# A change to a kernel

A Trainium2 kernel in Tile for eight cores. Each change is traced through the code before it is run; then its result is given, and at the end why.

## The inputs

From the reference program:

~~~python
kernel_name = 'mk_prb_d1_jaxref_r8_336b27'
_drawn_inputs = setup_float32
def setup_float32(seed: int=0):
    np.random.seed(seed)
    _w = jnp.asarray
    def _L0_attn_setup():
        import jax, jax.numpy as jnp
        import numpy as np
        EPS = 1e-06
        def _rmsnorm(x, scale):
            var = jnp.mean(jnp.square(x), axis=-1, keepdims=True)
            return x * jax.lax.rsqrt(var + EPS) * scale
        key = jax.random.key(0)
        ks = jax.random.split(key, 6)
        B, S, D, H, Dh = (2, 256, 128, 16, 64)
        x = jax.random.normal(ks[0], (B, S, D), dtype=jnp.float32)
        norm_scale = jnp.ones((D,), dtype=jnp.float32)
        wq = jax.random.normal(ks[1], (D, H, Dh), dtype=jnp.float32) / np.sqrt(D)
        wk = jax.random.normal(ks[2], (D, H, Dh), dtype=jnp.float32) / np.sqrt(D)
        wv = jax.random.normal(ks[3], (D, H, Dh), dtype=jnp.float32) / np.sqrt(D)
        w_out = jax.random.normal(ks[4], (H, Dh, D), dtype=jnp.float32) / np.sqrt(H * Dh)
        b_out = jnp.zeros((D,), dtype=jnp.float32)
        return {'x': x, 'norm_scale': norm_scale, 'wq': wq, 'wk': wk, 'wv': wv, 'w_out': w_out, 'b_out': b_out}
    _L0_attn_in = _L0_attn_setup()
    def _L0_ffn_setup():
        import jax, jax.numpy as jnp
        import numpy as np
        EMB, HID, E, TOPK = (128, 512, 8, 2)
        key = jax.random.key(0)
        ks = jax.random.split(key, 10)
        s = 0.02
        return {'x': jax.random.normal(ks[0], (4, 256, EMB), jnp.float32), 'rw1': s * jax.random.normal(ks[1], (EMB, HID), jnp.float32), 'rb1': jnp.zeros((HID,), jnp.float32), 'rw2': s * jax.random.normal(ks[2], (HID, E), jnp.float32), 'rb2': jnp.zeros((E,), jnp.float32), 'w1': s * jax.random.normal(ks[3], (E, EMB, HID), jnp.float32), 'b1': jnp.zeros((E, HID), jnp.float32), 'w2': s * jax.random.normal(ks[4], (E, HID, EMB), jnp.float32), 'b2': jnp.zeros((E, EMB), jnp.float32)}
    _L0_ffn_in = _L0_ffn_setup()
    _d = {'L0_attn_x': _L0_attn_in['x'], 'L0_attn_norm_scale': _L0_attn_in['norm_scale'], 'L0_attn_wq': _L0_attn_in['wq'], 'L0_attn_wk': _L0_attn_in['wk'], 'L0_attn_wv': _L0_attn_in['wv'], 'L0_attn_w_out': _L0_attn_in['w_out'], 'L0_attn_b_out': _L0_attn_in['b_out'], 'L0_ffn_rw1': _L0_ffn_in['rw1'], 'L0_ffn_rb1': _L0_ffn_in['rb1'], 'L0_ffn_rw2': _L0_ffn_in['rw2'], 'L0_ffn_rb2': _L0_ffn_in['rb2'], 'L0_ffn_w1': _L0_ffn_in['w1'], 'L0_ffn_b1': _L0_ffn_in['b1'], 'L0_ffn_w2': _L0_ffn_in['w2'], 'L0_ffn_b2': _L0_ffn_in['b2']}
    _x0 = _d['L0_attn_x']
    _d['L0_attn_x'] = jax.random.normal(jax.random.fold_in(jax.random.key(0), 1), (16, 512, 128), dtype=_x0.dtype)
    del _x0
    return _d
def setup_float32(seed=0):
    import zlib
    import numpy as np
    out = dict(_drawn_inputs(seed))
    spreads = {'L0_attn_norm_scale': (1.0, 0.2),
     'L0_attn_b_out': (0.0, 0.1),
     'L0_ffn_rb1': (0.0, 0.277),
     'L0_ffn_rb2': (0.0, 0.1),
     'L0_ffn_b1': (0.0, 0.46),
     'L0_ffn_b2': (0.0, 0.1)}
    factors = {}
    for name, (base, spread) in spreads.items():
        noise = np.random.default_rng([zlib.crc32(name.encode()), seed]).standard_normal(out[name].shape)
        drawn = base * np.exp(spread * noise) if base else spread * noise
        out[name] = jnp.asarray(drawn.astype(out[name].dtype))
    for name, factor in factors.items():
        out[name] = (out[name] * factor).astype(out[name].dtype)
    return out
def setup_inputs():
    return {k: jnp.asarray(v).astype(jnp.bfloat16) for k, v in setup_float32(0).items()}
~~~

## The kernel

This version passes the check below.

~~~python
import numpy as np
import ml_dtypes
from contextlib import ExitStack
import concourse.bass as bass
from concourse import mybir
from concourse.kernels.custom_comms.mesh import tile_mesh_allgather_device
F32 = mybir.dt.float32
BF = mybir.dt.bfloat16
ACT = mybir.ActivationFunctionType
ALU = mybir.AluOpType
ET = mybir.EngineType
GROUP = [list(range(8))]
def input_shard_spec():
    return {"L0_attn_x": (("core_a", "core_b", "hbm"), None, None)}
def const_table():
    ident = np.eye(128, dtype=np.float32)
    ones = np.ones((128, 32), np.float32)
    io = np.zeros((128, 8), np.float32)
    io[:] = np.arange(8)
    return np.concatenate([ident, ones, io], 1).astype(ml_dtypes.bfloat16)
def kernel(tc, ins, outs):
    nc = tc.nc
    out = outs[0]
    x = ins["L0_attn_x"]
    ct = const_table()
    ctab = nc.inline_tensor(ct, name="ctab")
    with ExitStack() as st:
        cp = st.enter_context(tc.sbuf_pool(name="consts", bufs=1))
        wp = st.enter_context(tc.sbuf_pool(name="work", bufs=2))
        pp = st.enter_context(tc.sbuf_pool(name="probs", bufs=4))
        ps = st.enter_context(tc.psum_pool(name="psS", bufs=3))
        pa = st.enter_context(tc.psum_pool(name="psA", bufs=2))
        dp = st.enter_context(tc.tile_pool(name="dram", bufs=2, space=bass.MemoryType.DRAM))
        def acc(shape=(128, 512), dt=F32):
            return pa.tile(list(shape), dt, tag="acc", name="acc")
        def stile(shape=(128, 2, 512), dt=F32):
            return ps.tile(list(shape), dt, tag="S", name="S")
        xs = cp.tile([128, 2, 4, 128], BF, name="xs")
        nc.sync.dma_start(out=xs[:, 0], in_=x[0].rearrange("(p j) d -> p j d", j=4))
        C = cp.tile([128, ct.shape[1]], BF, name="C")
        nc.scalar.dma_start(out=C[:], in_=ctab[:, :])
        nc.sync.dma_start(out=xs[:, 1], in_=x[1].rearrange("(p j) d -> p j d", j=4))
        ident = C[:, 0:128]
        ONE = C[:, 128:160]
        IO8 = C[:, 160:168]
        rw1 = cp.tile([128, 512], BF, name="rw1")
        nc.scalar.dma_start(out=rw1[:], in_=ins["L0_ffn_rw1"][:, :])
        nsc = cp.tile([128, 1], BF, name="nsc")
        nc.sync.dma_start(out=nsc[:], in_=ins["L0_attn_norm_scale"].rearrange("(p o) -> p o", o=1))
        rb1 = cp.tile([128, 4], BF, name="rb1")
        nc.scalar.dma_start(out=rb1[:], in_=ins["L0_ffn_rb1"].rearrange("(c p) -> p c", p=128))
        wq = cp.tile([128, 1024], BF, name="wq")
        wk = cp.tile([128, 1024], BF, name="wk")
        wv = cp.tile([128, 1024], BF, name="wv")
        nc.sync.dma_start(out=wk[:], in_=ins["L0_attn_wk"].rearrange("d h e -> d (h e)"))
        nc.sync.dma_start(out=wq[:], in_=ins["L0_attn_wq"].rearrange("d h e -> d (h e)"))
        nc.sync.dma_start(out=wv[:], in_=ins["L0_attn_wv"].rearrange("d h e -> d (h e)"))
        rw2 = cp.tile([128, 4, 8], BF, name="rw2")
        nc.sync.dma_start(out=rw2[:], in_=ins["L0_ffn_rw2"].rearrange("(c p) e -> p c e", p=128))
        rb2 = cp.tile([128, 8], BF, name="rb2")
        nc.sync.dma_start(out=rb2[:], in_=bass.AP(ins["L0_ffn_rb2"].tensor if hasattr(ins["L0_ffn_rb2"], "tensor") else ins["L0_ffn_rb2"], 0, [[0, 128], [1, 8]]))
        bo = cp.tile([128, 128], BF, name="bo")
        nc.sync.dma_start(out=bo[:], in_=bass.AP(ins["L0_attn_b_out"].tensor if hasattr(ins["L0_attn_b_out"], "tensor") else ins["L0_attn_b_out"], 0, [[0, 128], [1, 128]]))
        wo = cp.tile([128, 8, 128], BF, name="wo")
        nc.sync.dma_start(out=wo[:], in_=ins["L0_attn_w_out"].rearrange("(c h) e d -> (h e) c d", h=2))
        w1 = cp.tile([128, 8, 512], BF, name="w1")
        w2 = cp.tile([128, 8, 4, 128], BF, name="w2")
        b1 = cp.tile([128, 8, 4], BF, name="b1")
        B2X = cp.tile([128, 8, 128], BF, name="B2X")
        nc.gpsimd.memset(B2X[:], 0.0)
        neghalf = cp.tile([128, 16], F32, name="neghalf")
        nc.gpsimd.memset(neghalf[:], -0.5)
        nsf = cp.tile([128, 1], F32, name="nsf")
        nc.vector.tensor_copy(nsf[:], nsc[:])
        rb1f = cp.tile([128, 4], F32, name="rb1f")
        nc.vector.tensor_copy(rb1f[:], rb1[:])
        xnT = cp.tile([128, 2, 512], BF, name="xnT")
        hT = cp.tile([128, 2, 512], BF, name="hT")
        def layernorm(b):
            mv = wp.tile([128, 4, 2], F32, name="mv")
            for j in range(4):
                bs = wp.tile([128, 6], F32, name="bs")
                nc.vector.bn_stats(bs[:], xs[:, b, j])
                nc.vector.bn_aggr(mv[:, j], bs[:])
            vv = wp.tile([128, 2, 4], F32, name="vv")
            nc.vector.tensor_scalar(vv[:, 0], mv[:, :, 1], 1.0 + 1e-6, 1e-11, ALU.mult, ALU.add)
            nc.vector.tensor_scalar(vv[:, 1], mv[:, :, 1], 1e-5, None, ALU.add)
            rs = wp.tile([128, 2, 4], F32, name="rs")
            nc.gpsimd.tensor_tensor(rs[:, 0], vv[:, 0], neghalf[:, 0:4], ALU.pow)
            nc.gpsimd.tensor_tensor(rs[:, 1], vv[:, 1], neghalf[:, 0:4], ALU.pow)
            nb = wp.tile([128, 4], F32, name="nb")
            nc.vector.scalar_tensor_tensor(nb[:], mv[:, :, 0], -1.0, rs[:, 1], ALU.mult, ALU.mult)
            xn = wp.tile([128, 4, 128], BF, name="xn")
            hh = wp.tile([128, 4, 128], BF, name="hh")
            for j in range(4):
                nc.vector.tensor_scalar(hh[:, j], xs[:, b, j], mv[:, j, 0:1], rs[:, 0, j:j + 1], ALU.subtract, ALU.mult)
                nc.scalar.activation(xn[:, j], xs[:, b, j], ACT.Identity, scale=rs[:, 1, j:j + 1], bias=nb[:, j:j + 1])
            for which, (src, dst) in enumerate(((hh, hT), (xn, xnT))):
                t = acc((128, 512), BF)
                for j in range(4):
                    nc.tensor.transpose(t[:, j * 128:(j + 1) * 128], src[:, j], ident)
                if which == 0:
                    nc.vector.tensor_scalar(dst[:, b], t[:], nsf[:, 0:1], None, ALU.mult)
                else:
                    nc.vector.tensor_copy(dst[:, b], t[:])
        rh = cp.tile([128, 2, 4, 512], BF, name="rh")
        def router_up(b):
            for c2 in range(2):
                t = stile()
                for h in range(2):
                    c = c2 * 2 + h
                    nc.tensor.matmul(t[:, h], rw1[:, c * 128:(c + 1) * 128], xnT[:, b], start=True, stop=True)
                for h in range(2):
                    c = c2 * 2 + h
                    nc.scalar.activation(rh[:, b, c], t[:, h], ACT.Silu, bias=rb1f[:, c:c + 1])
        V = cp.tile([128, 8, 1024], BF, name="V")
        qT = cp.tile([128, 8, 1024], BF, name="qT")
        kT = cp.tile([128, 8, 1024], BF, name="kT")
        def proj_qk(n):
            b, pr = units[n]
            for w, dst in ((wk, kT), (wq, qT)):
                t = acc()
                nc.tensor.matmul(t[:], w[:, pr * 128:(pr + 1) * 128], hT[:, b], start=True, stop=True)
                nc.vector.tensor_copy(dst[:, pr, b * 512:(b + 1) * 512], t[:])
        def proj_v(b, j, half):
            t = acc()
            nc.tensor.matmul(t[:], hT[:, b, j * 128:(j + 1) * 128], wv[:, half * 512:(half + 1) * 512], start=True, stop=True)
            nc.vector.tensor_copy(V[:, b * 4 + j, half * 512:(half + 1) * 512], t[:])
        def scores(n, P, k0):
            b, pr = units[n]
            for kc in (k0, k0 + 1):
                S = stile()
                for a in range(2):
                    nc.tensor.matmul(S[:, a], kT[64 * a:64 * a + 64, pr, b * 512 + kc * 128:b * 512 + kc * 128 + 128],
                                     qT[64 * a:64 * a + 64, pr, b * 512:(b + 1) * 512], start=True, stop=True)
                nc.scalar.activation(P[:, kc], S[:], ACT.Exp, scale=0.125)
        Osb = cp.tile([128, 16, 512], BF, name="Osb")
        nv = cp.tile([128, 16, 512], BF, name="nv")
        def pv(n):
            b, pr = units[n]
            P = Pq[n]
            O = acc()
            for kc in range(4):
                for a in range(2):
                    h = 2 * pr + a
                    nc.tensor.matmul(O[64 * a:64 * a + 64], V[:, b * 4 + kc, h * 64:(h + 1) * 64], P[:, kc, a],
                                     start=(kc == 0), stop=(kc == 3))
            nc.vector.tensor_copy(Osb[:, n], O[:])
        def zsum(n):
            Z = acc()
            for kc in range(4):
                for q in range(4):
                    nc.tensor.matmul(Z[32 * q:32 * q + 32], ONE, Pq[n + q // 2][:, kc, q % 2],
                                     start=(kc == 0), stop=(kc == 3), tile_position=(0, 32 * q))
            Zs = wp.tile([128, 512], F32, name="Zs")
            for q in range(4):
                pass
            nc.vector.tensor_copy(Zs[:], Z[:])
            zc = wp.tile([64, 32], F32, name="zc")
            nc.sync.dma_start(out=zc[:], in_=Zs[0:128:32, :])
            rc = wp.tile([64, 32], F32, name="rc")
            nc.vector.reciprocal(rc[:], zc[:])
            rcb = wp.tile([64, 32], BF, name="rcb")
            nc.vector.tensor_copy(rcb[:], rc[:])
            D = dp.tile([4, 512], BF, name="D")
            nc.sync.dma_start(out=D[:, :].rearrange("r (p f) -> (r p) f", f=32), in_=rcb[:])
            RB = wp.tile([128, 2, 512], BF, name="RB")
            for a in range(2):
                src = D[a:4:2, :].rearrange("u (o f) -> o u f", o=1).to_broadcast((64, 2, 512))
                nc.sync.dma_start(out=RB[64 * a:64 * a + 64], in_=src)
            nc.vector.tensor_tensor(nv[:, n:n + 2], Osb[:, n:n + 2], RB[:], ALU.mult)
        units = [(b, pr) for b in range(2) for pr in range(8)]
        Pq = {}
        res = cp.tile([128, 2, 4, 128], F32, name="res")
        we = cp.tile([128, 8, 8], F32, name="we")
        weT = cp.tile([128, 128], BF, name="weT")
        layernorm(0)
        router_up(0)
        proj_qk(0)
        layernorm(1)
        router_up(1)
        proj_qk(1)
        nc.scalar.dma_start(out=w1[:], in_=ins["L0_ffn_w1"].rearrange("e d h -> d e h"))
        nc.scalar.dma_start(out=b1[:], in_=ins["L0_ffn_b1"].rearrange("e (c p) -> p e c", p=128))
        nc.scalar.dma_start(out=w2[:], in_=ins["L0_ffn_w2"].rearrange("e (c p) d -> p e c d", p=128))
        for t in range(8):
            nc.gpsimd.dma_start(out=B2X[t * 8:(t + 1) * 8, t], in_=ins["L0_ffn_b2"][:, :])
        b1f = cp.tile([128, 8, 4], F32, name="b1f")
        nc.gpsimd.tensor_copy(b1f[:], b1[:])
        for b in range(2):
            for j in range(4):
                nc.gpsimd.tensor_tensor(res[:, b, j], xs[:, b, j], bo[:], ALU.add)
        def router_down():
            t = acc((128, 8, 8))
            for b in range(2):
                for j in range(4):
                    for c in range(4):
                        nc.tensor.matmul(t[:, b * 4 + j], rh[:, b, c, j * 128:(j + 1) * 128], rw2[:, c], start=(c == 0), stop=(c == 3))
            lg = wp.tile([128, 8, 8], F32, name="lg")
            nc.vector.tensor_tensor(lg[:], t[:], rb2[:, None, :].to_broadcast((128, 8, 8)), ALU.add)
            m8 = wp.tile([128, 8, 8], F32, name="m8")
            i8 = wp.tile([128, 8, 8], mybir.dt.uint32, name="i8")
            for k in range(8):
                nc.vector.max(m8[:, k], lg[:, k])
                nc.vector.max_index(i8[:, k], m8[:, k], lg[:, k])
            i8f = wp.tile([128, 8, 2], F32, name="i8f")
            nc.vector.tensor_copy(i8f[:], i8[:, :, 0:2])
            dl = wp.tile([128, 8], F32, name="dl")
            nc.vector.tensor_tensor(dl[:], m8[:, :, 1], m8[:, :, 0], ALU.subtract)
            ex = wp.tile([128, 2, 8], F32, name="ex")
            nc.scalar.activation(ex[:, 1], dl[:], ACT.Exp)
            den = wp.tile([128, 8], F32, name="den")
            nc.vector.tensor_scalar(den[:], ex[:, 1], 1.0, None, ALU.add)
            nc.vector.reciprocal(ex[:, 0], den[:])
            nc.vector.tensor_tensor(ex[:, 1], ex[:, 1], ex[:, 0], ALU.mult)
            oh = wp.tile([128, 2, 8, 8], F32, name="oh")
            for k in range(2):
                nc.vector.tensor_tensor(oh[:, k], IO8[:, None, :].to_broadcast((128, 8, 8)), i8f[:, :, k:k + 1].to_broadcast((128, 8, 8)), ALU.is_equal)
                nc.vector.tensor_tensor(oh[:, k], oh[:, k], ex[:, k, :, None].to_broadcast((128, 8, 8)), ALU.mult)
            nc.vector.tensor_tensor(we[:], oh[:, 0], oh[:, 1], ALU.add)
            web = wp.tile([128, 128], BF, name="web")
            nc.vector.memset(web[:], 0.0)
            nc.vector.tensor_copy(web[:, 0:64], we[:].rearrange("p t e -> p (t e)"))
            tt = acc((128, 128), BF)
            nc.tensor.transpose(tt[:], web[:], ident)
            nc.vector.tensor_copy(weT[:], tt[:])
        def outproj(b):
            t = acc()
            for j in range(4):
                o = t[:, j * 128:(j + 1) * 128]
                for pr in range(8):
                    nc.tensor.matmul(o, nv[:, b * 8 + pr, j * 128:(j + 1) * 128], wo[:, pr], start=(pr == 0), stop=False)
                nc.tensor.matmul(o, weT[:], B2X[:, b * 4 + j], start=False, stop=True)
            nc.vector.tensor_tensor(res[:, b].rearrange("p j d -> p (j d)"), res[:, b].rearrange("p j d -> p (j d)"), t[:], ALU.add)
        vjobs = [(0, j, h) for h in range(2) for j in range(4)] + [(1, j, h) for h in range(2) for j in range(4)]
        for n in range(17):
            with tc.manual_schedule(engines={ET.PE, ET.Activation}):
                if n < 16:
                    Pq[n] = pp.tile([128, 4, 2, 512], BF, name="P")
                    scores(n, Pq[n], 0)
                if n == 0:
                    for _ in range(4):
                        proj_v(*vjobs.pop(0))
                if n >= 1:
                    pv(n - 1)
                if n < 16:
                    scores(n, Pq[n], 2)
                if n == 0:
                    router_down()
                if n + 2 < 16:
                    proj_qk(n + 2)
                if vjobs and n >= 1:
                    proj_v(*vjobs.pop(0))
                if n % 2 == 0 and n >= 2:
                    zsum(n - 2)
                if n == 11:
                    outproj(0)
        for e in range(8):
            for b in range(2):
                fh = wp.tile([128, 4, 512], BF, name="fh")
                for c2 in range(2):
                    t = stile()
                    for h in range(2):
                        c = c2 * 2 + h
                        nc.tensor.matmul(t[:, h], w1[:, e, c * 128:(c + 1) * 128], xnT[:, b], start=True, stop=True)
                    for h in range(2):
                        c = c2 * 2 + h
                        nc.scalar.activation(fh[:, c], t[:, h], ACT.Silu, bias=b1f[:, e, c:c + 1])
                y = acc()
                for j in range(4):
                    for c in range(4):
                        nc.tensor.matmul(y[:, j * 128:(j + 1) * 128], fh[:, c, j * 128:(j + 1) * 128], w2[:, e, c], start=(c == 0), stop=(c == 3))
                for j in range(4):
                    nc.vector.scalar_tensor_tensor(res[:, b, j], y[:, j * 128:(j + 1) * 128], we[:, b * 4 + j, e:e + 1], res[:, b, j], ALU.mult, ALU.add)
            if e == 0:
                outproj(1)
        for b in range(2):
            mine = cp.tile([128, 512], BF, name=f"mine{b}")
            nc.vector.tensor_copy(mine[:], res[:, b].rearrange("p j d -> p (j d)"))
            every = cp.tile([128, 8, 512], BF, name=f"every{b}")
            tile_mesh_allgather_device(tc, every[:], mine[:], "R p f -> S p R f", replica_groups=GROUP)
            nc.sync.dma_start(out=out[b:16:2].rearrange("R (p j) d -> p R (j d)", j=4), in_=every[:])
~~~

## The check

Each version is built for the chip and then run in the instruction-level simulator with its race detector on. The run must end, and the outputs must be finite and agree with the reference within bounds. A version can fail by a data race, a semaphore race, a deadlock, NaN or inf, wrong values, a read of memory that it has not written, or a refusal by the build. The simulator fills memory that was never written with NaN and refuses most reads of bytes that still belong to an earlier tile. Tile gives a tile its slot at its first write; tiles of one tag take their slots in the order in which the code first writes them, while other ready work may be reordered; a deadlock over slots is found when the kernel is built.

## Change 1, to the kernel above

~~~diff
--- before.py
+++ after.py
@@ -10,14 +10,20 @@
 ALU = mybir.AluOpType
 ET = mybir.EngineType
 GROUP = [list(range(8))]
+I32 = mybir.dt.int32
+NB = 23
 def input_shard_spec():
     return {"L0_attn_x": (("core_a", "core_b", "hbm"), None, None)}
 def const_table():
     ident = np.eye(128, dtype=np.float32)
-    ones = np.ones((128, 32), np.float32)
+    ones = np.ones((128, 128), np.float32)
     io = np.zeros((128, 8), np.float32)
     io[:] = np.arange(8)
-    return np.concatenate([ident, ones, io], 1).astype(ml_dtypes.bfloat16)
+    lower = np.triu(np.ones((128, 128), np.float32), 1)
+    kb = np.zeros((128, 24), np.float32)
+    kb[:] = 128 * np.arange(24)
+    row = np.arange(128, dtype=np.float32)[:, None]
+    return np.concatenate([ident, ones, io, lower, kb, row], 1).astype(ml_dtypes.bfloat16)
 def kernel(tc, ins, outs):
     nc = tc.nc
     out = outs[0]
@@ -31,6 +37,7 @@
         ps = st.enter_context(tc.psum_pool(name="psS", bufs=3))
         pa = st.enter_context(tc.psum_pool(name="psA", bufs=2))
         dp = st.enter_context(tc.tile_pool(name="dram", bufs=2, space=bass.MemoryType.DRAM))
+        dp1 = st.enter_context(tc.tile_pool(name="dram1", bufs=1, space=bass.MemoryType.DRAM))
         def acc(shape=(128, 512), dt=F32):
             return pa.tile(list(shape), dt, tag="acc", name="acc")
         def stile(shape=(128, 2, 512), dt=F32):
@@ -42,7 +49,11 @@
         nc.sync.dma_start(out=xs[:, 1], in_=x[1].rearrange("(p j) d -> p j d", j=4))
         ident = C[:, 0:128]
         ONE = C[:, 128:160]
-        IO8 = C[:, 160:168]
+        ONES = C[:, 128:256]
+        IO8 = C[:, 256:264]
+        LOW = C[:, 264:392]
+        KB = C[:, 392:392 + NB]
+        ROW = C[:, 416:417]
         rw1 = cp.tile([128, 512], BF, name="rw1")
         nc.scalar.dma_start(out=rw1[:], in_=ins["L0_ffn_rw1"][:, :])
         nsc = cp.tile([128, 1], BF, name="nsc")
@@ -63,9 +74,13 @@
         nc.sync.dma_start(out=bo[:], in_=bass.AP(ins["L0_attn_b_out"].tensor if hasattr(ins["L0_attn_b_out"], "tensor") else ins["L0_attn_b_out"], 0, [[0, 128], [1, 128]]))
         wo = cp.tile([128, 8, 128], BF, name="wo")
         nc.sync.dma_start(out=wo[:], in_=ins["L0_attn_w_out"].rearrange("(c h) e d -> (h e) c d", h=2))
-        w1 = cp.tile([128, 8, 512], BF, name="w1")
-        w2 = cp.tile([128, 8, 4, 128], BF, name="w2")
-        b1 = cp.tile([128, 8, 4], BF, name="b1")
+        B1P = cp.tile([128, 512], BF, name="B1P")
+        nc.gpsimd.memset(B1P[:], 0.0)
+        zero = cp.tile([128, NB * 128], BF, name="zero")
+        nc.gpsimd.memset(zero[:], 0.0)
+        xbuf = dp1.tile([NB * 128, 128], BF, name="xbuf")
+        ybuf = dp1.tile([NB * 128, 128], BF, name="ybuf")
+        nc.gpsimd.dma_start(out=xbuf[:, :].rearrange("(p k) d -> p (k d)", p=128), in_=zero[:])
         B2X = cp.tile([128, 8, 128], BF, name="B2X")
         nc.gpsimd.memset(B2X[:], 0.0)
         neghalf = cp.tile([128, 16], F32, name="neghalf")
@@ -76,7 +91,9 @@
         nc.vector.tensor_copy(rb1f[:], rb1[:])
         xnT = cp.tile([128, 2, 512], BF, name="xnT")
         hT = cp.tile([128, 2, 512], BF, name="hT")
+        xnt = cp.tile([128, 2, 4, 128], BF, name="xnt")
         def layernorm(b):
+            xn = xnt[:, b]
             mv = wp.tile([128, 4, 2], F32, name="mv")
             for j in range(4):
                 bs = wp.tile([128, 6], F32, name="bs")
@@ -90,7 +107,6 @@
             nc.gpsimd.tensor_tensor(rs[:, 1], vv[:, 1], neghalf[:, 0:4], ALU.pow)
             nb = wp.tile([128, 4], F32, name="nb")
             nc.vector.scalar_tensor_tensor(nb[:], mv[:, :, 0], -1.0, rs[:, 1], ALU.mult, ALU.mult)
-            xn = wp.tile([128, 4, 128], BF, name="xn")
             hh = wp.tile([128, 4, 128], BF, name="hh")
             for j in range(4):
                 nc.vector.tensor_scalar(hh[:, j], xs[:, b, j], mv[:, j, 0:1], rs[:, 0, j:j + 1], ALU.subtract, ALU.mult)
@@ -114,14 +130,15 @@
                     c = c2 * 2 + h
                     nc.scalar.activation(rh[:, b, c], t[:, h], ACT.Silu, bias=rb1f[:, c:c + 1])
         V = cp.tile([128, 8, 1024], BF, name="V")
-        qT = cp.tile([128, 8, 1024], BF, name="qT")
-        kT = cp.tile([128, 8, 1024], BF, name="kT")
+        QK = {}
+        Osb = {}
         def proj_qk(n):
             b, pr = units[n]
-            for w, dst in ((wk, kT), (wq, qT)):
+            QK[n] = wp.tile([128, 2, 512], BF, name="QK", bufs=4)
+            for i, w in enumerate((wk, wq)):
                 t = acc()
                 nc.tensor.matmul(t[:], w[:, pr * 128:(pr + 1) * 128], hT[:, b], start=True, stop=True)
-                nc.vector.tensor_copy(dst[:, pr, b * 512:(b + 1) * 512], t[:])
+                nc.vector.tensor_copy(QK[n][:, i], t[:])
         def proj_v(b, j, half):
             t = acc()
             nc.tensor.matmul(t[:], hT[:, b, j * 128:(j + 1) * 128], wv[:, half * 512:(half + 1) * 512], start=True, stop=True)
@@ -131,10 +148,9 @@
             for kc in (k0, k0 + 1):
                 S = stile()
                 for a in range(2):
-                    nc.tensor.matmul(S[:, a], kT[64 * a:64 * a + 64, pr, b * 512 + kc * 128:b * 512 + kc * 128 + 128],
-                                     qT[64 * a:64 * a + 64, pr, b * 512:(b + 1) * 512], start=True, stop=True)
+                    nc.tensor.matmul(S[:, a], QK[n][64 * a:64 * a + 64, 0, kc * 128:kc * 128 + 128],
+                                     QK[n][64 * a:64 * a + 64, 1], start=True, stop=True)
                 nc.scalar.activation(P[:, kc], S[:], ACT.Exp, scale=0.125)
-        Osb = cp.tile([128, 16, 512], BF, name="Osb")
         nv = cp.tile([128, 16, 512], BF, name="nv")
         def pv(n):
             b, pr = units[n]
@@ -145,7 +161,9 @@
                     h = 2 * pr + a
                     nc.tensor.matmul(O[64 * a:64 * a + 64], V[:, b * 4 + kc, h * 64:(h + 1) * 64], P[:, kc, a],
                                      start=(kc == 0), stop=(kc == 3))
-            nc.vector.tensor_copy(Osb[:, n], O[:])
+            if n % 2 == 0:
+                Osb[n] = wp.tile([128, 2, 512], BF, name="Osb", bufs=3)
+            nc.vector.tensor_copy(Osb[n - n % 2][:, n % 2], O[:])
         def zsum(n):
             Z = acc()
             for kc in range(4):
@@ -168,11 +186,23 @@
             for a in range(2):
                 src = D[a:4:2, :].rearrange("u (o f) -> o u f", o=1).to_broadcast((64, 2, 512))
                 nc.sync.dma_start(out=RB[64 * a:64 * a + 64], in_=src)
-            nc.vector.tensor_tensor(nv[:, n:n + 2], Osb[:, n:n + 2], RB[:], ALU.mult)
+            nc.vector.tensor_tensor(nv[:, n:n + 2], Osb[n][:], RB[:], ALU.mult)
         units = [(b, pr) for b in range(2) for pr in range(8)]
         Pq = {}
         res = cp.tile([128, 2, 4, 128], F32, name="res")
-        we = cp.tile([128, 8, 8], F32, name="we")
+        ex = cp.tile([128, 2, 8], F32, name="ex")
+        oh = cp.tile([128, 2, 8, 8], BF, name="oh")
+        ohp = cp.tile([128, 2, 8, 8], F32, name="ohp")
+        cnt = cp.tile([128, 8, 8], BF, name="cnt")
+        pos = cp.tile([128, 2, 8], I32, name="pos")
+        bei = cp.tile([1, NB], I32, name="bei")
+        OHB = cp.tile([128, 24], BF, name="OHB")
+        web = cp.tile([128, 128], BF, name="web")
+        bb = cp.tile([128, 4, 24], F32, name="bb")
+        xg = cp.tile([128, NB, 128], BF, name="xg")
+        xT = cp.tile([128, NB, 128], BF, name="xT")
+        w1b = cp.tile([128, NB, 512], BF, name="w1b")
+        w2b = cp.tile([128, NB, 4, 128], BF, name="w2b")
         weT = cp.tile([128, 128], BF, name="weT")
         layernorm(0)
         router_up(0)
@@ -180,13 +210,9 @@
         layernorm(1)
         router_up(1)
         proj_qk(1)
-        nc.scalar.dma_start(out=w1[:], in_=ins["L0_ffn_w1"].rearrange("e d h -> d e h"))
-        nc.scalar.dma_start(out=b1[:], in_=ins["L0_ffn_b1"].rearrange("e (c p) -> p e c", p=128))
-        nc.scalar.dma_start(out=w2[:], in_=ins["L0_ffn_w2"].rearrange("e (c p) d -> p e c d", p=128))
+        nc.sync.dma_start(out=B1P[0:8, :], in_=ins["L0_ffn_b1"][:, :])
         for t in range(8):
-            nc.gpsimd.dma_start(out=B2X[t * 8:(t + 1) * 8, t], in_=ins["L0_ffn_b2"][:, :])
-        b1f = cp.tile([128, 8, 4], F32, name="b1f")
-        nc.gpsimd.tensor_copy(b1f[:], b1[:])
+            nc.sync.dma_start(out=B2X[t * 8:(t + 1) * 8, t], in_=ins["L0_ffn_b2"][:, :])
         for b in range(2):
             for j in range(4):
                 nc.gpsimd.tensor_tensor(res[:, b, j], xs[:, b, j], bo[:], ALU.add)
@@ -207,23 +233,132 @@
             nc.vector.tensor_copy(i8f[:], i8[:, :, 0:2])
             dl = wp.tile([128, 8], F32, name="dl")
             nc.vector.tensor_tensor(dl[:], m8[:, :, 1], m8[:, :, 0], ALU.subtract)
-            ex = wp.tile([128, 2, 8], F32, name="ex")
             nc.scalar.activation(ex[:, 1], dl[:], ACT.Exp)
             den = wp.tile([128, 8], F32, name="den")
             nc.vector.tensor_scalar(den[:], ex[:, 1], 1.0, None, ALU.add)
             nc.vector.reciprocal(ex[:, 0], den[:])
             nc.vector.tensor_tensor(ex[:, 1], ex[:, 1], ex[:, 0], ALU.mult)
-            oh = wp.tile([128, 2, 8, 8], F32, name="oh")
             for k in range(2):
                 nc.vector.tensor_tensor(oh[:, k], IO8[:, None, :].to_broadcast((128, 8, 8)), i8f[:, :, k:k + 1].to_broadcast((128, 8, 8)), ALU.is_equal)
-                nc.vector.tensor_tensor(oh[:, k], oh[:, k], ex[:, k, :, None].to_broadcast((128, 8, 8)), ALU.mult)
-            nc.vector.tensor_tensor(we[:], oh[:, 0], oh[:, 1], ALU.add)
-            web = wp.tile([128, 128], BF, name="web")
+            nc.vector.tensor_tensor(cnt[:], oh[:, 0], oh[:, 1], ALU.add)
+        def dispatch():
+            pf = acc((128, 2, 8, 8))
+            nc.tensor.matmul(pf[:, 0], LOW, cnt[:], start=True, stop=False)
+            for s in range(1, 8):
+                nc.tensor.matmul(pf[:, 0, s:8], ONES, cnt[:, 0:8 - s], start=False, stop=(s == 7))
+            for s in range(8):
+                nc.tensor.matmul(pf[:, 1, 0], ONES, cnt[:, s], start=(s == 0), stop=(s == 7))
+            ci = wp.tile([128, 8], I32, name="ci")
+            nc.vector.tensor_scalar(ci[:], pf[:, 1, 0], 127.0, None, ALU.add)
+            nc.vector.tensor_scalar(ci[:], ci[:], -128, None, ALU.bitwise_and)
+            inc = wp.tile([128, 8], F32, name="inc")
+            onf = wp.tile([128, 8], F32, name="onf")
+            nc.vector.memset(onf[:], 1.0)
+            nbf = wp.tile([128, 8], F32, name="nbf")
+            nc.vector.tensor_copy(nbf[:], ci[:])
+            nc.vector.tensor_tensor_scan(inc[:], onf[:], nbf[:], 0.0, ALU.mult, ALU.add)
+            sta = wp.tile([128, 8], F32, name="sta")
+            nc.vector.tensor_tensor(sta[:], inc[:], nbf[:], ALU.subtract)
+            ps_ = wp.tile([128, 8, 8], F32, name="ps_")
+            nc.vector.tensor_tensor(ps_[:], pf[:, 0], sta[:, None, :].to_broadcast((128, 8, 8)), ALU.add)
+            for k in range(2):
+                tm = wp.tile([128, 8, 8], F32, name="tm")
+                nc.vector.tensor_tensor(tm[:], ps_[:], oh[:, k], ALU.mult)
+                tr = wp.tile([128, 8], F32, name="tr")
+                nc.vector.reduce_sum(tr[:], tm[:], axis=mybir.AxisListType.X)
+                nc.vector.tensor_copy(pos[:, k], tr[:])
+            cm = wp.tile([128, NB, 8], F32, name="cm")
+            nc.vector.tensor_tensor(cm[:], inc[:, None, :].to_broadcast((128, NB, 8)), KB[:, :, None].to_broadcast((128, NB, 8)), ALU.is_le)
+            bf = wp.tile([128, NB], F32, name="bf")
+            nc.vector.reduce_sum(bf[:], cm[:], axis=mybir.AxisListType.X)
+            nc.vector.tensor_scalar(bf[:], bf[:], 7.0, None, ALU.min)
+            nc.vector.tensor_copy(bei[:], bf[0:1])
+            rowf = wp.tile([128, 1], F32, name="rowf")
+            nc.vector.tensor_copy(rowf[:], ROW)
+            nc.vector.tensor_scalar(OHB[:, 0:NB], bf[:], rowf[:, 0:1], None, ALU.is_equal)
+            prev = []
+            for t in range(8):
+                for k in range(2):
+                    i = nc.gpsimd.indirect_dma_start(out=xbuf[:, :], out_offset=bass.IndirectOffsetOnAxis(ap=pos[:, k, t:t + 1], axis=0),
+                                                     in_=xnt[:, t // 4, t % 4], in_offset=None)
+                    for q in prev:
+                        tc.declare_no_dep(i.ins, q, reason="rows of one permutation are disjoint")
+                    prev.append(i.ins)
+            for k in range(NB):
+                ev = nc.sync.value_load(bei[0:1, k:k + 1], min_val=0, max_val=7)
+                nc.sync.dma_start(out=w1b[:, k], in_=ins["L0_ffn_w1"][bass.ds(ev, 1)].rearrange("o d h -> (o d) h"))
+                nc.sync.dma_start(out=w2b[:, k], in_=ins["L0_ffn_w2"][bass.ds(ev, 1)].rearrange("o (p c) d -> p (o c) d", c=4))
+            for k in range(2):
+                nc.vector.tensor_tensor(ohp[:, k], oh[:, k], ex[:, k, :, None].to_broadcast((128, 8, 8)), ALU.mult)
             nc.vector.memset(web[:], 0.0)
-            nc.vector.tensor_copy(web[:, 0:64], we[:].rearrange("p t e -> p (t e)"))
+            nc.vector.tensor_tensor(web[:, 0:64].rearrange("p (t e) -> p t e", e=8), ohp[:, 0], ohp[:, 1], ALU.add)
+        def dispatch2():
             tt = acc((128, 128), BF)
             nc.tensor.transpose(tt[:], web[:], ident)
             nc.vector.tensor_copy(weT[:], tt[:])
+            t = acc((128, 4, 24))
+            for c in range(4):
+                nc.tensor.matmul(t[:, c, 0:NB], B1P[:, c:512:4], OHB[:, 0:NB], start=True, stop=True)
+            nc.vector.tensor_copy(bb[:, :, 0:NB], t[:, :, 0:NB])
+            for g in range(0, NB, 6):
+                e = min(NB, g + 6)
+                nc.sync.dma_start(out=xg[:, g:e], in_=xbuf[g * 128:e * 128, :].rearrange("(k p) d -> p k d", p=128))
+        def xpose(g):
+            e = min(NB, g + 4)
+            t = acc((128, 4, 128), BF)
+            for k in range(g, e):
+                nc.tensor.transpose(t[:, k - g], xg[:, k], ident)
+            nc.vector.tensor_copy(xT[:, g:e], t[:, 0:e - g])
+        def moe_up(k0):
+            n = min(2, NB - k0)
+            S = stile((128, 2, 4, 128))
+            by_pe = (k0 // 2) % 2 == 0
+            for i in range(n):
+                for c in range(4):
+                    nc.tensor.matmul(S[:, i, c], w1b[:, k0 + i, c:512:4], xT[:, k0 + i], start=(c == 0), stop=(c == 3 and not by_pe))
+                if by_pe:
+                    for c in range(4):
+                        nc.tensor.matmul(S[:, i, c], B1P[:, c:512:4], OHB[:, k0 + i:k0 + i + 1].to_broadcast((128, 128)), start=False, stop=(c == 3))
+            fh = wp.tile([128, 2, 4, 128], BF, name="fh", bufs=4)
+            if by_pe:
+                nc.scalar.activation(fh[:, 0:n], S[:, 0:n], ACT.Silu)
+            else:
+                pre = wp.tile([128, 2, 4, 128], BF, name="pre")
+                nc.vector.tensor_tensor(pre[:, 0:n], S[:, 0:n], bb[:, :, k0:k0 + n].rearrange("p c k -> p k c")[:, :, :, None].to_broadcast((128, n, 4, 128)), ALU.add)
+                nc.scalar.activation(fh[:, 0:n], pre[:, 0:n], ACT.Silu)
+            return fh
+        def moe_down(k0, fh, y):
+            for i in range(min(2, NB - k0)):
+                o = y[:, (k0 + i) % 4]
+                for c in range(4):
+                    nc.tensor.matmul(o, fh[:, i, c], w2b[:, k0 + i, c], start=(c == 0), stop=(c == 3))
+        def moe():
+            with tc.manual_schedule(engines={ET.PE, ET.Activation}):
+                xpose(0)
+                xpose(4)
+                fhs = {0: moe_up(0)}
+                y = None
+                for k0 in range(0, NB, 2):
+                    if k0 % 4 == 0 and k0 + 8 < NB:
+                        xpose(k0 + 8)
+                    if k0 + 2 < NB:
+                        fhs[k0 + 2] = moe_up(k0 + 2)
+                    if k0 % 4 == 0:
+                        y = acc((128, 4, 128))
+                    moe_down(k0, fhs.pop(k0), y)
+                    if k0 % 4 == 2 or k0 + 2 >= NB:
+                        g = k0 // 4 * 4
+                        e = min(NB, g + 4)
+                        ysb = wp.tile([128, 4, 128], BF, name="ysb")
+                        nc.vector.tensor_copy(ysb[:, 0:e - g], y[:, 0:e - g])
+                        nc.sync.dma_start(out=ybuf[g * 128:e * 128, :].rearrange("(k p) d -> p k d", p=128), in_=ysb[:, 0:e - g])
+            for t in range(8):
+                for k in range(2):
+                    yg = wp.tile([128, 128], BF, name="yg", bufs=4)
+                    nc.gpsimd.indirect_dma_start(out=yg[:], out_offset=None, in_=ybuf[:, :],
+                                                 in_offset=bass.IndirectOffsetOnAxis(ap=pos[:, k, t:t + 1], axis=0))
+                    r = res[:, t // 4, t % 4]
+                    nc.vector.scalar_tensor_tensor(r, yg[:], ex[:, k, t:t + 1], r, ALU.mult, ALU.add)
         def outproj(b):
             t = acc()
             for j in range(4):
@@ -233,7 +368,15 @@
                 nc.tensor.matmul(o, weT[:], B2X[:, b * 4 + j], start=False, stop=True)
             nc.vector.tensor_tensor(res[:, b].rearrange("p j d -> p (j d)"), res[:, b].rearrange("p j d -> p (j d)"), t[:], ALU.add)
         vjobs = [(0, j, h) for h in range(2) for j in range(4)] + [(1, j, h) for h in range(2) for j in range(4)]
+        def send(b):
+            mine = cp.tile([128, 512], BF, name=f"mine{b}")
+            nc.vector.tensor_copy(mine[:], res[:, b].rearrange("p j d -> p (j d)"))
+            every = cp.tile([128, 8, 512], BF, name=f"every{b}")
+            tile_mesh_allgather_device(tc, every[:], mine[:], "R p f -> S p R f", replica_groups=GROUP)
+            nc.sync.dma_start(out=out[b:16:2].rearrange("R (p j) d -> p R (j d)", j=4), in_=every[:])
         for n in range(17):
+            if n == 9:
+                moe()
             with tc.manual_schedule(engines={ET.PE, ET.Activation}):
                 if n < 16:
                     Pq[n] = pp.tile([128, 4, 2, 512], BF, name="P")
@@ -253,30 +396,13 @@
                     proj_v(*vjobs.pop(0))
                 if n % 2 == 0 and n >= 2:
                     zsum(n - 2)
+                if n == 1:
+                    dispatch()
+                if n == 2:
+                    dispatch2()
                 if n == 11:
                     outproj(0)
-        for e in range(8):
-            for b in range(2):
-                fh = wp.tile([128, 4, 512], BF, name="fh")
-                for c2 in range(2):
-                    t = stile()
-                    for h in range(2):
-                        c = c2 * 2 + h
-                        nc.tensor.matmul(t[:, h], w1[:, e, c * 128:(c + 1) * 128], xnT[:, b], start=True, stop=True)
-                    for h in range(2):
-                        c = c2 * 2 + h
-                        nc.scalar.activation(fh[:, c], t[:, h], ACT.Silu, bias=b1f[:, e, c:c + 1])
-                y = acc()
-                for j in range(4):
-                    for c in range(4):
-                        nc.tensor.matmul(y[:, j * 128:(j + 1) * 128], fh[:, c, j * 128:(j + 1) * 128], w2[:, e, c], start=(c == 0), stop=(c == 3))
-                for j in range(4):
-                    nc.vector.scalar_tensor_tensor(res[:, b, j], y[:, j * 128:(j + 1) * 128], we[:, b * 4 + j, e:e + 1], res[:, b, j], ALU.mult, ALU.add)
-            if e == 0:
-                outproj(1)
-        for b in range(2):
-            mine = cp.tile([128, 512], BF, name=f"mine{b}")
-            nc.vector.tensor_copy(mine[:], res[:, b].rearrange("p j d -> p (j d)"))
-            every = cp.tile([128, 8, 512], BF, name=f"every{b}")
-            tile_mesh_allgather_device(tc, every[:], mine[:], "R p f -> S p R f", replica_groups=GROUP)
-            nc.sync.dma_start(out=out[b:16:2].rearrange("R (p j) d -> p R (j d)", j=4), in_=every[:])
+            if n == 13:
+                send(0)
+        outproj(1)
+        send(1)
~~~

### Trace

1. The diff, hunk by hunk.
 - `const_table`: `ones` widens to 128 columns; `lower`, `kb`, `row` are added; C has 128+128+8+128+24+1 = 417 columns.
 - `dp1`: a one-slot DRAM pool for `xbuf` and `ybuf`, each [2944, 128] BF.
 - Views `ONES`, `IO8`, `LOW`, `KB`, `ROW` of C.
 - `w1`, `w2`, `b1` go; `B1P`, `zero` arrive with memsets and a fill of `xbuf`.
 - `xn` becomes a view of the constant tile `xnt`.
 - `qT`, `kT` become tag `QK` with four slots; `Osb` becomes a tag with three.
 - New constants: `ex`, `oh`, `ohp`, `cnt`, `pos`, `bei`, `OHB`, `web`, `bb`, `xg`, `xT`, `w1b`, `w2b`; `we` goes.
 - Dense weight loads are replaced by per-block loads; B2X loads move to sync.
 - `router_down` is cut, and `dispatch`, `dispatch2`, `xpose`, `moe_up`, `moe_down`, `moe`, `send` are added.
 - The loop calls `moe()` before n=9, `dispatch` at 1, `dispatch2` at 2, `send(0)` at 13; `outproj(1)` and `send(1)` follow.

2. Constant columns. `ident` is 0:128, ones 128:256, io 256:264, lower 264:392, kb 392:416, row 416. The views match. Values 128*k for k < 24 and 0..127 are exact in bf16.

3. Is NB = 23 enough? A core has 2*512 = 1024 tokens, two experts each, 2048 assignments. Rounding eight counts up to 128 gives at most 2048 + 8*127 = 3064 rows, whole blocks at most floor(23.9) = 23. The constant fits, and every `pos` is below 2944.

4. Positions. `LOW[i, j]` is 1 for i < j, so the first matmul counts earlier partitions of the same t. Trip s=1 adds cnt[0:7] to columns 1:8, s=4 adds cnt[0:4] to 4:8, s=7 adds cnt[0] to column 7. All write columns already marked by the starting matmul, so they add. `pf[:, 1, 0]` then starts, clearing the bank's bits but not the data of `pf[:, 0]`, which is complete; the Trainium skill's PSUM page says only bits are cleared. The sums are right.

5. Blocks. The scan state is 1*state + nbf, an inclusive sum; `sta` subtracts it back. `bf[k]` counts experts whose end is at or below 128k, which is the expert owning block k, capped at 7. `bei` gets partition 0 only. `OHB` columns 0:23 are written and only those are read.

6. Weight layout. `w1b[:, k, c:512:4]` gives hidden unit 4p+c on partition p; `w2b` uses `(p c)` with c=4, the same unit. `B1P[:, c:512:4]` agrees, and rows 8:128 are zero from the memset.

7. Does interleaving groups in one bank lose sums? `S[:, i]` is 4*128*4 = 2048 bytes, one bank. c=0 starts and clears; c=1..3 find clear bits and overwrite; the bias matmuls find set bits and add. Blocks i=0 and i=1 use different banks. At k0=22, n=1 and only bank 0 is read. This closes on `start=(c == 0)`.

8. PSUM space: `S` is two banks times three, `acc` one bank times two, eight banks in all. `acc((128, 4, 24))` and the transposes fit one bank.

9. Slots of `acc` in `moe`: at k0=0 `xpose(8)` is first written before y; at k0=2 no `acc` is taken; y is copied after `moe_down(2)`. At k0=20 and 22, y covers blocks 20..22 and is copied at k0=22 for e-g = 3. No cycle appears. For `QK`, `proj_qk(n+2)` takes the slot of n-2, whose scores precede it. `Osb` at n=6 takes the slot of 0, used by `zsum(0)` at n=2.

10. Scatter order. The sixteen scatters are declared independent and their rows are distinct by step 4. `dispatch2` reads `xbuf` after them. Whether the reader's waits cover all sixteen after `declare_no_dep` depends on the builder, so it stays open.

11. SBUF space: the added tiles are large, so a sum is due, in bytes per partition. First the constants before the new block: xs 2048, C 834, rw1 1024, wq/wk/wv 6144, rw2+rb2 80, bo 256, wo 2048, B1P 1024, zero 5888, B2X/xnT/hT/xnt 8192. Sum 27538.
 - rh is 2*4*512*2 = 8192, V 16384, nv 16384, res 4096: running 72594.
 - w1b is 23*512*2 = 23552, w2b 23552, xg 5888, xT 5888: 58880 more, running 131474.
 - mine and every, two names each: 2*(1024+8192) = 18432, running 149906.
 - work: QK 4*2048 = 8192, Osb 3*2048 = 6144, fh 4*2048 = 8192, pre 4096, ysb 2048, yg 1024, hh 2048, Zs 4096, RB 4096: 39936, running 189842.
 - P: 4*8192 = 32768, running 222610.
 Small tiles are not yet counted.

12. The limit: the Trainium skill's SBUF page gives 224 KiB active and about 208 KiB, 212992 bytes, usable after the descriptor scratch. 222610 exceeds it by 9618 bytes before any small tile. Small ones add roughly 7 KiB: lg, m8, i8 1536; ps_, tm 1024; cm 1472; zc, rc, rcb 640; oh, ohp, cnt, web, weT, bb about 1800; and the rest.

13. Is the counting rule wrong for the passing code? The same rule there gives 11856 (xs, C 336, rw1, projections, wo, bo) + w1, w2 16384 + B2X, xnT, hT 6144 + rh 8192 + V, qT, kT 49152 + Osb, nv 32768 + res 4096 + mine, every 18432 = 147024. The work pool adds fh 8192, Zs and RB 8192, hh and xn 4096, giving 167504; P gives 200272. With about 4 KiB of small tiles that is near 204500, below 212992. The rule is consistent with a passing build.

14. Can freed tiles give room back? Each constant has its own name in a pool of one buffer, hence its own slot, and all pools stay open until the end of the one `ExitStack`. `zero` is dead early, but its tag keeps its 5888 bytes; even returning it would leave 216722. Nothing printed closes the excess.

15. Weighing. Routing, layout and PSUM accumulation trace correctly, and the scatter ordering is open. The space excess holds on every schedule and is met at build, before any instruction runs. The forecast is a refusal for lack of SBUF space; the residual doubt is an allocator that overlays dead tiles.

Verdict before the run: the build refuses it (chance of passing: 14 in 100).

### Result

The version was refused by the build.

~~~text
ValueError: Not enough space for pool "probs" with 32 kb per partition, max_allocated=0 in MemoryType.SB. There was 14.4375 kb per partition left
Pool allocated at kernel.py:43
~~~

## Trying a fix

Steps 11 and 12 found it: "probs" needs 32 KiB, four `P` tiles, and 14.4375 KiB is left, so 17.5625 KiB is missing. A repair must supply that; dead `zero` and `rh` can hold `xT` and `xg`, and three `P` slots suffice.

~~~diff
--- before.py
+++ after.py
@@ -34,5 +34,5 @@
         cp = st.enter_context(tc.sbuf_pool(name="consts", bufs=1))
         wp = st.enter_context(tc.sbuf_pool(name="work", bufs=2))
-        pp = st.enter_context(tc.sbuf_pool(name="probs", bufs=4))
+        pp = st.enter_context(tc.sbuf_pool(name="probs", bufs=3))
         ps = st.enter_context(tc.psum_pool(name="psS", bufs=3))
         pa = st.enter_context(tc.psum_pool(name="psA", bufs=2))
@@ -200,6 +200,6 @@
         web = cp.tile([128, 128], BF, name="web")
         bb = cp.tile([128, 4, 24], F32, name="bb")
-        xg = cp.tile([128, NB, 128], BF, name="xg")
-        xT = cp.tile([128, NB, 128], BF, name="xT")
+        xg = rh[:].rearrange("p b c f -> p (b c f)")[:, 0:NB * 128].rearrange("p (k d) -> p k d", d=128)
+        xT = zero[:].rearrange("p (k d) -> p k d", d=128)
         w1b = cp.tile([128, NB, 512], BF, name="w1b")
         w2b = cp.tile([128, NB, 4, 128], BF, name="w2b")
~~~

The two views return 11.5 KiB, so 25.9375 KiB is left for a pool of 24 KiB. `rh` is last read in `router_down`, `zero` by the fill of `xbuf`, both before the new writes. `P` of n reuses the slot of n-3, whose `pv` and `zsum` come earlier on PE. Only 1.9375 KiB remains for anything allocated later, and the open scatter ordering of step 10 or the 23 register loads may hide a second fault. Chance of passing: 62 in 100.

The patched version passed the check.

The run confirms that the two views and three `P` slots bring the pools within the space; the version was not run on a chip. The patch cures the fault for the check: the space is really given back. Savings of 5.75, 5.75 and 8 KiB are all needed to cover the gap. It gives up the fourth `P` slot. `fh`, with `bufs=4` while `moe` holds two, is another place to mend: two slots fewer give 4 KiB, which is too little alone but could stand in for one of the two views.

## Why change 1 failed

Each named constant in a pool of one buffer keeps its own slot, and each tag takes its `bufs` times its largest tile, until the one `ExitStack` closes. A tile that is dead early therefore gives nothing back unless the code reuses it. The refusal itself shows this. Before the change one dense copy of `w1` and `w2`, 16384 bytes together, stood where `w1b` and `w2b` take 47104, and the pools fitted.

On a chip. The build refuses this version, so no program exists and nothing reaches a chip.

The trace in hindsight. The forecast was right, and by the real cause. Steps 11 and 12 decided it, and the sums of the listed tiles in steps 11, 13 and 14 recount exactly.

Two estimates are low. Step 13 gives the passing version "about 4 KiB" of small tiles; unpadded they come to 5246 bytes, so its total is near 205500, still below 212992. Step 12 says small tiles add "roughly 7 KiB"; unpadded, those in the code come to 7930 bytes, about 7.7 KiB. The message, taken with 208 KiB, implies 8366, padding included.

Step 15's residual doubt about overlaying dead tiles is settled: the build refused. Step 10's scatter order was left open on the builder's behaviour; the patched version keeps those lines and passed the check.

To carry over. When a change replaces resident tensors with per-block copies, add up every constant name and every tag times its `bufs` against the usable SBUF, and include the last SBUF pool opened, since here that is where the shortage appeared.
